# A change to a kernel

A Trainium2 kernel in raw Bass. Each change is traced through the code before it is run; then its result is given, and at the end why.

## The inputs

From the reference program:

~~~python
kernel_name = 'mk_flamingo_gated_d1_seqx_r4_bf30a1'
~~~

The reference program's inputs, by name, type and shape:

~~~text
x: float32 [16, 128, 256]
ctx_1024: float32 [16, 128, 256]
g_xattn: float32 [1]
g_ffn: float32 [1]
L0_xattn_W_reduce: float32 [256, 256]
L0_xattn_b_reduce: float32 [256]
L0_ffn_kernel: bfloat16 [256, 256]
L0_ffn_input_scale: float32 [1]
L0_ffn_kernel_scale: float32 [1]
L0_ffn_bias: bfloat16 [256]
~~~

## The kernel

This version passes the check below.

~~~python
from contextlib import ExitStack
import concourse.bass as bass
from concourse import mybir
F32 = mybir.dt.float32
BF16 = mybir.dt.bfloat16
FP8 = mybir.dt.float8e4
I32 = mybir.dt.int32
ALU = mybir.AluOpType
ACT = mybir.ActivationFunctionType
P = 128
WINDOW = 20
EPS = 1e-5
OUTSIDE = 1e30
ROUND_4_BITS = 1.5 * 2.0 ** 20
E4M3_LEAST_NORMAL = 2.0 ** -6
E4M3_LARGEST = 448.0
def flamingo_block(nc, x, x_t, ctx, ctx_t, w_t, b_col, b_row, w_ffn, bias_ffn, scalars, out):
    D = 256
    DC = D // P
    PAIR = 2 * D
    PAIRS = x.shape[1] // PAIR
    NB = 2
    assert x.shape[0] == P and PAIRS >= 8 and PAIRS % 2 == 0
    with ExitStack() as stack:
        def sb(name, shape, dt=F32):
            return stack.enter_context(nc.sbuf_tensor(name, shape, dt))
        def bank(name, shape, dt=F32):
            return stack.enter_context(nc.psum_tensor(name, shape, dt))
        def sem(name):
            return stack.enter_context(nc.semaphore(name))
        x_sb = sb("x_sb", [P, PAIRS * PAIR])
        ctx_sb = sb("ctx_sb", [P, PAIRS * PAIR])
        ctxt_sb = sb("ctxt_sb", [P, PAIRS * PAIR])
        xt_sb = sb("xt_sb", [P, 2, DC, NB, P])
        keys_sb = sb("keys_sb", [P, 2, DC, NB, P])
        neg_sb = sb("neg_sb", [P, 2, NB, P])
        probs_sb = sb("probs_sb", [P, 2, NB, P])
        probst_sb = sb("probst_sb", [P, 2, NB, P])
        normed_sb = sb("normed_sb", [P, 2, NB, DC, P], BF16)
        quant_sb = sb("quant_sb", [P, 2, NB, DC, P], FP8)
        wide_sb = sb("wide_sb", [P, 2, NB, DC, P], BF16)
        y_sb = sb("y_sb", [P, 2, NB, D], BF16)
        negmin_sb = sb("negmin_sb", [P, 2, NB])
        rowsum_sb = sb("rowsum_sb", [P, 2, NB])
        recip_sb = sb("recip_sb", [P, 2, NB])
        gate_sb = sb("gate_sb", [P, 2, NB])
        bn1_sb = sb("bn1_sb", [P, 2, NB, 6])
        mv1_sb = sb("mv1_sb", [P, 2, NB, 2])
        var1_sb = sb("var1_sb", [P, 2, NB])
        rstd1_sb = sb("rstd1_sb", [P, 2, NB])
        bn2_sb = sb("bn2_sb", [P, 2, NB, 6])
        mv2_sb = sb("mv2_sb", [P, 2, NB, 2])
        var2_sb = sb("var2_sb", [P, 2, NB])
        negmean2_sb = sb("negmean2_sb", [P, 2, NB])
        rstd2_sb = sb("rstd2_sb", [P, 2, NB])
        w_sb = sb("w_sb", [P, DC, D])
        wc_sb = sb("wc_sb", [P, DC, D])
        wstat_sb = sb("wstat_sb", [P, DC + 1, 6])
        wmean_sb = sb("wmean_sb", [P, DC + 1, 2])
        bcol_sb = sb("bcol_sb", [P, DC])
        brow_sb = sb("brow_sb", [P, D])
        bc_sb = sb("bc_sb", [P, DC])
        wf_sb = sb("wf_sb", [P, DC * D], BF16)
        wq_sb = sb("wq_sb", [P, DC, D], BF16)
        bias_sb = sb("bias_sb", [P, NB, D], BF16)
        scal_sb = sb("scal_sb", [P, 4])
        tanh_sb = sb("tanh_sb", [P, 2])
        inv_sb = sb("inv_sb", [P, 2])
        prod_sb = sb("prod_sb", [P, 1])
        half_sb = sb("half_sb", [P, NB])
        band_sb = sb("band_sb", [P, P])
        ident_sb = sb("ident_sb", [P, P])
        identb_sb = sb("identb_sb", [P, P], BF16)
        r_u = sb("r_u", [P, PAIR])
        r_m = sb("r_m", [P, PAIR])
        r_q = sb("r_q", [P, PAIR])
        keys_ps = bank("keys_ps", [P, DC, NB * P])
        scores_ps = [bank(f"scores_ps{h}", [P, 512]) for h in range(NB)]
        probst_ps = bank("probst_ps", [P, 4, P])
        attn_ps = [bank(f"attn_ps{h}", [P, 512]) for h in range(NB)]
        normedt_ps = bank("normedt_ps", [P, 2 * NB, DC, P], BF16)
        ffn_ps = bank("ffn_ps", [P, NB, D])
        x_landed = [sem("x_landed0"), sem("x_landed1")]
        xt_landed = [sem("xt_landed0"), sem("xt_landed1")]
        ctx_landed = [sem("ctx_landed0"), sem("ctx_landed1")]
        ctxt_landed = [sem("ctxt_landed0"), sem("ctxt_landed1")]
        w_landed = sem("w_landed")
        b_landed = sem("b_landed")
        scalars_landed = sem("scalars_landed")
        ffn_landed = sem("ffn_landed")
        stored = sem("stored")
        pool_step = sem("pool_step")
        consts_made = sem("consts_made")
        tanh_made = sem("tanh_made")
        inv_made = sem("inv_made")
        w_centred = sem("w_centred")
        dve_step = sem("dve_step")
        wq_made = sem("wq_made")
        keys_done = sem("keys_done")
        keys_copied = sem("keys_copied")
        scores_done = sem("scores_done")
        masked = sem("masked")
        probs_done = sem("probs_done")
        probst_done = sem("probst_done")
        probst_copied = sem("probst_copied")
        attn_done = sem("attn_done")
        recip_done = sem("recip_done")
        gate_done = sem("gate_done")
        resid_done = sem("resid_done")
        bn1_done = sem("bn1_done")
        stats1_done = sem("stats1_done")
        var1_done = sem("var1_done")
        rstd1_done = sem("rstd1_done")
        bn2_done = sem("bn2_done")
        stats2_done = sem("stats2_done")
        var2_done = sem("var2_done")
        rstd2_done = sem("rstd2_done")
        normed = sem("normed")
        normedt_done = sem("normedt_done")
        quantized = sem("quantized")
        ffn_done = sem("ffn_done")
        y_copied = sem("y_copied")
        y_biased = sem("y_biased")
        result_done = sem("result_done")
        block = stack.enter_context(nc.Block())
        def landed_count(p, parity):
            return (p - parity) * 8 + 16
        def run(engine, step, first, last, lo, hi):
            for i in range(first, lo):
                step(i, i % 2)
            for i in range(lo, hi, 2):
                step(i, lo % 2, full=True)
                step(i + 1, (lo + 1) % 2, full=True)
            for i in range(hi, last + 1):
                step(i, i % 2)
        def cols(p, start, size):
            return bass.ds(p * PAIR + start, size)
        @block.sync
        def _(sp):
            def load(p, parity, first=False):
                for dst, src, landed in ((ctxt_sb, ctx_t, ctxt_landed), (x_sb, x, x_landed), (ctx_sb, ctx, ctx_landed)):
                    if not first:
                        sp.wait_ge(landed[parity], landed_count(p - 2, parity))
                    sp.dma_start(dst[:, cols(p, 0, PAIR)], src[:, cols(p, 0, PAIR)]).then_inc(landed[parity], 16)
                    if dst is ctxt_sb:
                        if not first:
                            sp.wait_ge(scores_done, (p - 2) * NB + NB)
                        sp.dma_start(xt_sb[:, parity].rearrange("p c b r -> p (c b r)"),
                                     x_t[:, cols(p, 0, PAIR)]).then_inc(xt_landed[parity], 16)
            def store(p):
                sp.wait_ge(result_done, p * NB + NB)
                sp.dma_start(out[:, cols(p, 0, PAIR)], x_sb[:, cols(p, 0, PAIR)]).then_inc(stored, 16)
            def step(i, parity, full=False):
                if full or i + 2 < PAIRS:
                    load(i + 2, parity)
                if full or i >= 2:
                    store(i - 2)
            sp.dma_start(w_sb[:, :, :].rearrange("p c o -> p (c o)"), w_t).then_inc(w_landed, 16)
            load(0, 0, first=True)
            load(1, 1, first=True)
            run(sp, step, 0, PAIRS + 1, 2, 6)
            sp.wait_ge(stored, 16 * PAIRS)
        @block.gpsimd
        def _(pool):
            made = [0]
            def link(ins):
                made[0] += 1
                ins.then_inc(pool_step, 1)
                pool.wait_ge(pool_step, made[0])
            link(nc.gpsimd.memset(ident_sb[:, :], 0.0))
            link(nc.gpsimd.affine_select(out=ident_sb[:, :], in_=ident_sb[:, :], compare_op=ALU.not_equal, fill=1.0,
                                         base=0, pattern=[[-1, P]], channel_multiplier=1))
            link(nc.gpsimd.memset(half_sb[:, :], -0.5))
            link(nc.gpsimd.memset(band_sb[:, :], 0.0))
            link(nc.gpsimd.affine_select(out=band_sb[:, :], in_=band_sb[:, :], compare_op=ALU.is_ge, fill=OUTSIDE,
                                         base=WINDOW, pattern=[[-1, P]], channel_multiplier=1))
            link(nc.gpsimd.affine_select(out=band_sb[:, :], in_=band_sb[:, :], compare_op=ALU.is_ge, fill=OUTSIDE,
                                         base=WINDOW, pattern=[[1, P]], channel_multiplier=-1))
            nc.gpsimd.tensor_copy(identb_sb[:, :], ident_sb[:, :]).then_inc(consts_made, 1)
            def rstd1(p, s):
                pool.wait_ge(stats1_done, p * NB + NB)
                nc.gpsimd.tensor_scalar(var1_sb[:, s, :], mv1_sb[:, s, :, 1], 1.0, EPS,
                                        ALU.mult, ALU.add).then_inc(var1_done, 1)
                pool.wait_ge(var1_done, p + 1)
                nc.gpsimd.tensor_tensor(rstd1_sb[:, s, :], var1_sb[:, s, :], half_sb[:, :],
                                        ALU.pow).then_inc(rstd1_done, 1)
            def norm2(p, s):
                pool.wait_ge(stats2_done, p * NB + NB)
                nc.gpsimd.tensor_scalar(var2_sb[:, s, :], mv2_sb[:, s, :, 1], 1.0, EPS,
                                        ALU.mult, ALU.add).then_inc(var2_done, 1)
                nc.gpsimd.tensor_scalar(negmean2_sb[:, s, :], mv2_sb[:, s, :, 0], -1.0, 0.0,
                                        ALU.mult, ALU.add).then_inc(var2_done, 1)
                pool.wait_ge(var2_done, p * 2 + 2)
                nc.gpsimd.tensor_tensor(rstd2_sb[:, s, :], var2_sb[:, s, :], half_sb[:, :],
                                        ALU.pow).then_inc(rstd2_done, 1)
                pool.wait_ge(rstd2_done, p + 1)
                for h in range(NB):
                    nc.gpsimd.tensor_scalar(normed_sb[:, s, h].rearrange("p c r -> p (c r)"), x_sb[:, cols(p, h * D, D)],
                                            negmean2_sb[:, s, h:h + 1], rstd2_sb[:, s, h:h + 1],
                                            ALU.add, ALU.mult).then_inc(normed, 1)
            def step(i, parity, full=False):
                if full or 0 <= i - 1 < PAIRS:
                    norm2(i - 1, 1 - parity)
                if full or i + 1 < PAIRS:
                    rstd1(i + 1, 1 - parity)
            rstd1(0, 0)
            run(pool, step, 0, PAIRS, 2, 6)
        @block.scalar
        def _(act):
            act.dma_start(scal_sb[:, :], scalars.partition_broadcast(P)).then_inc(scalars_landed, 16)
            act.dma_start(bcol_sb[:, :], b_col).then_inc(b_landed, 16)
            act.dma_start(brow_sb[:, :], b_row.partition_broadcast(P)).then_inc(b_landed, 16)
            act.dma_start(wf_sb[:, :], w_ffn).then_inc(ffn_landed, 16)
            for h in range(NB):
                act.dma_start(bias_sb[:, h, :], bias_ffn.partition_broadcast(P)).then_inc(ffn_landed, 16)
            act.wait_ge(scalars_landed, 16)
            nc.scalar.activation(tanh_sb[:, :], scal_sb[:, 0:2], ACT.Tanh).then_inc(tanh_made, 1)
            def copy_keys(p, s):
                act.wait_ge(keys_done, p + 1)
                for c in range(DC):
                    ins = nc.scalar.activation(keys_sb[:, s, c].rearrange("p b k -> p (b k)"), keys_ps[:, c, :],
                                               ACT.Identity, bias=bc_sb[:, c:c + 1])
                ins.then_inc(keys_copied, 1)
            def softmax(p, s):
                for h in range(NB):
                    act.wait_ge(masked, p * NB + h + 1)
                    nc.scalar.activation(probs_sb[:, s, h], neg_sb[:, s, h], ACT.Exp, bias=negmin_sb[:, s, h:h + 1],
                                         scale=-1.0, accum_out=rowsum_sb[:, s, h:h + 1]).then_inc(probs_done, 1)
            def copy_probst(p, s):
                act.wait_ge(probst_done, p + 1)
                nc.scalar.copy(probst_sb[:, s], probst_ps[:, 0:NB, :]).then_inc(probst_copied, 1)
            def quantize(p, s):
                act.wait_ge(normedt_done, p + 1)
                if p is 0:
                    act.wait_ge(inv_made, 1)
                nc.scalar.activation(quant_sb[:, s].rearrange("p b c r -> p (b c r)"),
                                     normedt_ps[:, 0:NB].rearrange("p b c r -> p (b c r)"), ACT.Copy,
                                     scale=inv_sb[:, 0:1], saturate=False).then_inc(quantized, 1)
            def copy_y(p, s):
                act.wait_ge(ffn_done, p + 1)
                nc.scalar.activation(y_sb[:, s], ffn_ps[:, :, :], ACT.Copy, scale=prod_sb[:, 0:1]).then_inc(y_copied, 1)
            def step(i, parity, full=False):
                if full or i < PAIRS:
                    softmax(i, parity)
                if full or i >= 2:
                    copy_y(i - 2, parity)
                if full or i < PAIRS:
                    copy_probst(i, parity)
                if full or i + 1 < PAIRS:
                    copy_keys(i + 1, 1 - parity)
                if full or 0 <= i - 1 < PAIRS:
                    quantize(i - 1, 1 - parity)
            act.wait_ge(w_centred, 1)
            copy_keys(0, 0)
            run(act, step, 0, PAIRS + 1, 2, 6)
        @block.vector
        def _(dve):
            made = [0]
            def link(ins):
                made[0] += 1
                ins.then_inc(dve_step, 1)
                dve.wait_ge(dve_step, made[0])
            def centre_weights():
                dve.wait_ge(w_landed, 16)
                for c in range(DC):
                    nc.vector.bn_stats(wstat_sb[:, c, :], w_sb[:, c, :])
                dve.wait_ge(b_landed, 32)
                link(nc.vector.bn_stats(wstat_sb[:, DC, :], brow_sb[:, :]))
                for c in range(DC + 1):
                    ins = nc.vector.bn_aggr(wmean_sb[:, c, :], wstat_sb[:, c, :])
                link(ins)
                for c in range(DC):
                    nc.vector.tensor_scalar(wc_sb[:, c, :], w_sb[:, c, :], wmean_sb[:, c, 0:1], -1.0,
                                            ALU.subtract, ALU.mult)
                nc.vector.tensor_scalar(bc_sb[:, :], bcol_sb[:, :], wmean_sb[:, DC, 0:1], -1.0,
                                        ALU.subtract, ALU.mult).then_inc(w_centred, 1)
            def scales():
                dve.wait_ge(scalars_landed, 16)
                nc.vector.tensor_scalar(prod_sb[:, :], scal_sb[:, 2:3], scal_sb[:, 3:4], None, ALU.mult)
                link(nc.vector.reciprocal(inv_sb[:, :], scal_sb[:, 2:4]))
            def round_e4m3fn(dst, src, scale):
                link(nc.vector.tensor_scalar(r_u[:, :], src, scale, None, ALU.mult))
                link(nc.vector.tensor_scalar(r_m[:, :].bitcast(I32), r_u[:, :].bitcast(I32), 0x7F800000, None,
                                             ALU.bitwise_and))
                link(nc.vector.tensor_scalar(r_m[:, :], r_m[:, :], E4M3_LEAST_NORMAL, ROUND_4_BITS, ALU.max, ALU.mult))
                link(nc.vector.tensor_tensor(r_q[:, :], r_u[:, :], r_m[:, :], ALU.add))
                link(nc.vector.tensor_tensor(r_q[:, :], r_q[:, :], r_m[:, :], ALU.subtract))
                link(nc.vector.tensor_tensor(r_u[:, :], r_q[:, :], r_q[:, :], ALU.mult))
                link(nc.vector.tensor_scalar(r_u[:, :], r_u[:, :], E4M3_LARGEST ** 2, 3e38, ALU.is_gt, ALU.mult))
                link(nc.vector.tensor_tensor(r_u[:, :], r_u[:, :], r_u[:, :], ALU.add))
                link(nc.vector.tensor_tensor(r_u[:, :], r_u[:, :], r_u[:, :], ALU.subtract))
                return nc.vector.tensor_tensor(dst, r_q[:, :], r_u[:, :], ALU.add)
            def bn1(p, s, h):
                if h == 0:
                    dve.wait_ge(x_landed[s], landed_count(p, s))
                nc.vector.bn_stats(bn1_sb[:, s, h, :], x_sb[:, cols(p, h * D, D)]).then_inc(bn1_done, 1)
            def aggr1(p, s):
                dve.wait_ge(bn1_done, p * NB + NB)
                for h in range(NB):
                    nc.vector.bn_aggr(mv1_sb[:, s, h, :], bn1_sb[:, s, h, :]).then_inc(stats1_done, 1)
            def mask(p, s):
                dve.wait_ge(rstd1_done, p + 1)
                for h in range(NB):
                    dve.wait_ge(scores_done, p * NB + h + 1)
                    nc.vector.tensor_tensor_reduce(neg_sb[:, s, h], scores_ps[h][:, 0:P], band_sb[:, :],
                                                   rstd1_sb[:, s, h:h + 1], 3e38, ALU.add, ALU.min,
                                                   negmin_sb[:, s, h:h + 1]).then_inc(masked, 1)
            def residual(p, s):
                dve.wait_ge(gate_done, p + 1)
                for h in range(NB):
                    dve.wait_ge(attn_done, p * NB + h + 1)
                    xs = x_sb[:, cols(p, h * D, D)]
                    nc.vector.scalar_tensor_tensor(out=xs, in0=attn_ps[h][:, 0:D], scalar=gate_sb[:, s, h:h + 1], in1=xs,
                                                   op0=ALU.mult, op1=ALU.add).then_inc(resid_done, 1)
            def bn2(p, s):
                for h in range(NB):
                    dve.wait_ge(resid_done, p * NB + h + 1)
                    nc.vector.bn_stats(bn2_sb[:, s, h, :], x_sb[:, cols(p, h * D, D)]).then_inc(bn2_done, 1)
            def aggr2(p, s):
                dve.wait_ge(bn2_done, p * NB + NB)
                for h in range(NB):
                    nc.vector.bn_aggr(mv2_sb[:, s, h, :], bn2_sb[:, s, h, :]).then_inc(stats2_done, 1)
            def reciprocal(p, s):
                dve.wait_ge(probs_done, p * NB + NB)
                nc.vector.reciprocal(recip_sb[:, s, :], rowsum_sb[:, s, :]).then_inc(recip_done, 1)
            def gate(p, s):
                dve.wait_ge(recip_done, p + 1)
                nc.vector.tensor_scalar(gate_sb[:, s, :], recip_sb[:, s, :], tanh_sb[:, 0:1], None,
                                        ALU.mult).then_inc(gate_done, 1)
            def add_bias(p, s):
                dve.wait_ge(y_copied, p + 1)
                nc.vector.tensor_tensor(y_sb[:, s], y_sb[:, s], bias_sb[:, :, :], ALU.add).then_inc(y_biased, 1)
            def result(p, s):
                dve.wait_ge(y_biased, p + 1)
                for h in range(NB):
                    xs = x_sb[:, cols(p, h * D, D)]
                    nc.vector.scalar_tensor_tensor(out=xs, in0=y_sb[:, s, h], scalar=tanh_sb[:, 1:2], in1=xs,
                                                   op0=ALU.mult, op1=ALU.add).then_inc(result_done, 1)
            def step(i, parity, full=False):
                other = 1 - parity
                if full or 0 <= i - 1 < PAIRS:
                    residual(i - 1, other)
                if full or i < PAIRS:
                    mask(i, parity)
                if full or 0 <= i - 1 < PAIRS:
                    bn2(i - 1, other)
                if full or i + 1 < PAIRS:
                    bn1(i + 1, other, 0)
                if full or 0 <= i - 1 < PAIRS:
                    aggr2(i - 1, other)
                if full or i + 1 < PAIRS:
                    bn1(i + 1, other, 1)
                if full or i < PAIRS:
                    reciprocal(i, parity)
                if full or i + 1 < PAIRS:
                    aggr1(i + 1, other)
                if full or i < PAIRS:
                    gate(i, parity)
                if full or i >= 2:
                    add_bias(i - 2, parity)
                    result(i - 2, parity)
                if i is 0:
                    dve.wait_ge(ffn_landed, 48)
                    round_e4m3fn(wq_sb[:, :, :].rearrange("p c f -> p (c f)"), wf_sb[:, :],
                                 inv_sb[:, 1:2]).then_inc(wq_made, 1)
            centre_weights()
            scales()
            nc.vector.memset(r_u[:, 0:1], 0.0).then_inc(inv_made, 1)
            bn1(0, 0, 0)
            bn1(0, 0, 1)
            aggr1(0, 0)
            dve.wait_ge(tanh_made, 1)
            dve.wait_ge(consts_made, 1)
            run(dve, step, 0, PAIRS + 1, 2, 6)
        @block.tensor
        def _(pe):
            def keys(p, s, o):
                if o == 0:
                    pe.wait_ge(ctxt_landed[s], landed_count(p, s))
                    if p is not 0:
                        pe.wait_ge(keys_copied, p)
                for c in range(DC):
                    ins = nc.tensor.matmul(keys_ps[:, o, :], wc_sb[:, c, o * P:(o + 1) * P],
                                           ctxt_sb[:, cols(p, c * NB * P, NB * P)],
                                           start=(c == 0), stop=(c == DC - 1))
                if o == DC - 1:
                    ins.then_inc(keys_done, 1)
            def scores(p, s):
                pe.wait_ge(xt_landed[s], landed_count(p, s))
                pe.wait_ge(keys_copied, p + 1)
                if p is not 0:
                    pe.wait_ge(masked, p * NB)
                for h in range(NB):
                    for c in range(DC):
                        ins = nc.tensor.matmul(scores_ps[h][:, 0:P], xt_sb[:, s, c, h, :], keys_sb[:, s, c, h, :],
                                               start=(c == 0), stop=(c == DC - 1))
                    ins.then_inc(scores_done, 1)
            def transpose_probs(p, s):
                pe.wait_ge(probs_done, p * NB + NB)
                if p is not 0:
                    pe.wait_ge(probst_copied, p)
                for h in range(NB):
                    ins = nc.tensor.transpose(probst_ps[:, h, :], probs_sb[:, s, h], ident_sb[:, :])
                ins.then_inc(probst_done, 1)
            def attend(p, s):
                pe.wait_ge(ctx_landed[s], landed_count(p, s))
                pe.wait_ge(probst_copied, p + 1)
                if p is not 0:
                    pe.wait_ge(resid_done, p * NB)
                for h in range(NB):
                    nc.tensor.matmul(attn_ps[h][:, 0:D], probst_sb[:, s, h], ctx_sb[:, cols(p, h * D, D)],
                                     start=True, stop=True).then_inc(attn_done, 1)
            def transpose_normed(p, s):
                pe.wait_ge(normed, p * NB + NB)
                if p is not 0:
                    pe.wait_ge(quantized, p)
                for h in range(NB):
                    for c in range(DC):
                        ins = nc.tensor.transpose(normedt_ps[:, h, c, :], normed_sb[:, s, h, c, :], identb_sb[:, :])
                ins.then_inc(normedt_done, 1)
            def ffn(p, s):
                pe.wait_ge(quantized, p + 1)
                if p is 0:
                    pe.wait_ge(wq_made, 1)
                else:
                    pe.wait_ge(y_copied, p)
                for h in range(NB):
                    for c in range(DC):
                        ins = nc.tensor.matmul(ffn_ps[:, h, :], quant_sb[:, s, h, c, :], wq_sb[:, c, :],
                                               start=(c == 0), stop=(c == DC - 1))
                ins.then_inc(ffn_done, 1)
            def step(i, parity, full=False):
                if full or i < PAIRS:
                    scores(i, parity)
                if full or i >= 2:
                    ffn(i - 2, parity)
                if full or i + 1 < PAIRS:
                    keys(i + 1, 1 - parity, 0)
                if full or i < PAIRS:
                    transpose_probs(i, parity)
                if full or i + 1 < PAIRS:
                    keys(i + 1, 1 - parity, 1)
                if full or i < PAIRS:
                    attend(i, parity)
                if full or 0 <= i - 1 < PAIRS:
                    transpose_normed(i - 1, 1 - parity)
            pe.wait_ge(w_centred, 1)
            for o in range(DC):
                keys(0, 0, o)
            pe.wait_ge(consts_made, 1)
            run(pe, step, 0, PAIRS + 1, 2, 6)
def kernel(x, ctx_1024, g_xattn, g_ffn, L0_xattn_W_reduce, L0_xattn_b_reduce, L0_ffn_kernel, L0_ffn_input_scale,
           L0_ffn_kernel_scale, L0_ffn_bias):
    import numpy as np
    import concourse.bacc as bacc
    from concourse.bass_utils import run_bass_kernel_spmd
    x, ctx, w, wf = (np.asarray(a) for a in (x, ctx_1024, L0_xattn_W_reduce, L0_ffn_kernel))
    B, S, D = x.shape
    chunks = D // P
    def rows(a):
        return np.ascontiguousarray(a.transpose(1, 0, 2).reshape(S, B * D))
    def features(a):
        return np.ascontiguousarray(a.reshape(B // 2, 2, S, chunks, P).transpose(4, 0, 3, 1, 2).reshape(P, B * D))
    arrays = {
        "x": rows(x),
        "x_t": features(x),
        "ctx": rows(ctx),
        "ctx_t": features(ctx),
        "w_t": np.ascontiguousarray(w.T.reshape(chunks, P, D).transpose(1, 0, 2).reshape(P, chunks * D)),
        "b_col": np.ascontiguousarray(np.asarray(L0_xattn_b_reduce).reshape(chunks, P).T),
        "b_row": np.asarray(L0_xattn_b_reduce),
        "w_ffn": np.ascontiguousarray(wf.reshape(chunks, P, D).transpose(1, 0, 2).reshape(P, chunks * D)),
        "bias_ffn": np.asarray(L0_ffn_bias),
        "scalars": np.concatenate([np.asarray(a) for a in (g_xattn, g_ffn, L0_ffn_input_scale, L0_ffn_kernel_scale)]),
    }
    nc = bacc.Bacc("TRN2", target_bir_lowering=False, num_devices=1)
    args = [nc.dram_tensor(f"in_{name}", a.shape, mybir.dt.from_np(a.dtype), kind="ExternalInput").ap()
            for name, a in arrays.items()]
    out = nc.dram_tensor("out", (S, B * D), F32, kind="ExternalOutput").ap()
    flamingo_block(nc, *args, out)
    r = run_bass_kernel_spmd(nc, [{f"in_{name}": a for name, a in arrays.items()}], core_ids=[0])
    got = r.results[0]["out"]
    return np.ascontiguousarray(got.reshape(S, B, D).transpose(1, 0, 2))
~~~

## The check

Each version is built for the chip and then run in the instruction-level simulator with its race detector on. The run must end, and the outputs must be finite and agree with the reference within bounds. A version can fail by a data race, a semaphore race, a deadlock, NaN or inf, wrong values, a read of memory that it has not written, or a refusal by the build. The simulator fills memory that was never written with NaN and refuses most reads of bytes that still belong to an earlier tile.

## Change 1, to the kernel above

~~~diff
--- before.py
+++ after.py
@@ -14,7 +14,8 @@
 ROUND_4_BITS = 1.5 * 2.0 ** 20
 E4M3_LEAST_NORMAL = 2.0 ** -6
 E4M3_LARGEST = 448.0
-def flamingo_block(nc, x, x_t, ctx, ctx_t, w_t, b_col, b_row, w_ffn, bias_ffn, scalars, out):
+WARM_UP = 8
+def flamingo_block(nc, x, x_t, ctx, ctx_t, w_t, small, ffn_consts, out):
     D = 256
     DC = D // P
     PAIR = 2 * D
@@ -57,13 +58,15 @@
         wc_sb = sb("wc_sb", [P, DC, D])
         wstat_sb = sb("wstat_sb", [P, DC + 1, 6])
         wmean_sb = sb("wmean_sb", [P, DC + 1, 2])
-        bcol_sb = sb("bcol_sb", [P, DC])
-        brow_sb = sb("brow_sb", [P, D])
+        small_sb = sb("small_sb", [P, 4 + DC + D])
+        scal_sb = small_sb[:, 0:4]
+        bcol_sb = small_sb[:, 4:4 + DC]
+        brow_sb = small_sb[:, 4 + DC:4 + DC + D]
         bc_sb = sb("bc_sb", [P, DC])
-        wf_sb = sb("wf_sb", [P, DC * D], BF16)
+        ffnc_sb = sb("ffnc_sb", [P, (DC + NB) * D], BF16)
+        wf_sb = ffnc_sb[:, 0:DC * D]
+        bias_sb = ffnc_sb[:, DC * D:(DC + NB) * D].rearrange("p (b f) -> p b f", b=NB)
         wq_sb = sb("wq_sb", [P, DC, D], BF16)
-        bias_sb = sb("bias_sb", [P, NB, D], BF16)
-        scal_sb = sb("scal_sb", [P, 4])
         tanh_sb = sb("tanh_sb", [P, 2])
         inv_sb = sb("inv_sb", [P, 2])
         prod_sb = sb("prod_sb", [P, 1])
@@ -73,7 +76,9 @@
         identb_sb = sb("identb_sb", [P, P], BF16)
         r_u = sb("r_u", [P, PAIR])
         r_m = sb("r_m", [P, PAIR])
-        r_q = sb("r_q", [P, PAIR])
+        r_q = sb("r_q", [P, PAIR], BF16)
+        r_c = sb("r_c", [P, PAIR], BF16)
+        warm_sb = sb("warm_sb", [P, PAIR], BF16)
         keys_ps = bank("keys_ps", [P, DC, NB * P])
         scores_ps = [bank(f"scores_ps{h}", [P, 512]) for h in range(NB)]
         probst_ps = bank("probst_ps", [P, 4, P])
@@ -85,15 +90,16 @@
         ctx_landed = [sem("ctx_landed0"), sem("ctx_landed1")]
         ctxt_landed = [sem("ctxt_landed0"), sem("ctxt_landed1")]
         w_landed = sem("w_landed")
-        b_landed = sem("b_landed")
-        scalars_landed = sem("scalars_landed")
+        small_landed = sem("small_landed")
         ffn_landed = sem("ffn_landed")
         stored = sem("stored")
         pool_step = sem("pool_step")
         consts_made = sem("consts_made")
         tanh_made = sem("tanh_made")
-        inv_made = sem("inv_made")
+        scales_made = sem("scales_made")
         w_centred = sem("w_centred")
+        b_centred = sem("b_centred")
+        zeros_made = sem("zeros_made")
         dve_step = sem("dve_step")
         wq_made = sem("wq_made")
         keys_done = sem("keys_done")
@@ -153,12 +159,14 @@
             def step(i, parity, full=False):
                 if full or i + 2 < PAIRS:
                     load(i + 2, parity)
-                if full or i >= 2:
-                    store(i - 2)
+                if full or i >= 3:
+                    store(i - 3)
             sp.dma_start(w_sb[:, :, :].rearrange("p c o -> p (c o)"), w_t).then_inc(w_landed, 16)
+            sp.dma_start(small_sb[:, :], small).then_inc(small_landed, 16)
             load(0, 0, first=True)
+            sp.dma_start(ffnc_sb[:, :], ffn_consts).then_inc(ffn_landed, 16)
             load(1, 1, first=True)
-            run(sp, step, 0, PAIRS + 1, 2, 6)
+            run(sp, step, 0, PAIRS + 2, 3, 5)
             sp.wait_ge(stored, 16 * PAIRS)
         @block.gpsimd
         def _(pool):
@@ -207,13 +215,8 @@
             run(pool, step, 0, PAIRS, 2, 6)
         @block.scalar
         def _(act):
-            act.dma_start(scal_sb[:, :], scalars.partition_broadcast(P)).then_inc(scalars_landed, 16)
-            act.dma_start(bcol_sb[:, :], b_col).then_inc(b_landed, 16)
-            act.dma_start(brow_sb[:, :], b_row.partition_broadcast(P)).then_inc(b_landed, 16)
-            act.dma_start(wf_sb[:, :], w_ffn).then_inc(ffn_landed, 16)
-            for h in range(NB):
-                act.dma_start(bias_sb[:, h, :], bias_ffn.partition_broadcast(P)).then_inc(ffn_landed, 16)
-            act.wait_ge(scalars_landed, 16)
+            nc.scalar.preload_act_table(ACT.Exp)
+            act.wait_ge(small_landed, 16)
             nc.scalar.activation(tanh_sb[:, :], scal_sb[:, 0:2], ACT.Tanh).then_inc(tanh_made, 1)
             def copy_keys(p, s):
                 act.wait_ge(keys_done, p + 1)
@@ -232,7 +235,7 @@
             def quantize(p, s):
                 act.wait_ge(normedt_done, p + 1)
                 if p is 0:
-                    act.wait_ge(inv_made, 1)
+                    act.wait_ge(scales_made, 2)
                 nc.scalar.activation(quant_sb[:, s].rearrange("p b c r -> p (b c r)"),
                                      normedt_ps[:, 0:NB].rearrange("p b c r -> p (b c r)"), ACT.Copy,
                                      scale=inv_sb[:, 0:1], saturate=False).then_inc(quantized, 1)
@@ -243,14 +246,14 @@
                 if full or i < PAIRS:
                     softmax(i, parity)
                 if full or i >= 2:
+                    quantize(i - 2, parity)
+                if full or i < PAIRS:
+                    copy_probst(i, parity)
+                if full or i + 1 < PAIRS:
+                    copy_keys(i + 1, 1 - parity)
+                if full or i >= 2:
                     copy_y(i - 2, parity)
-                if full or i < PAIRS:
-                    copy_probst(i, parity)
-                if full or i + 1 < PAIRS:
-                    copy_keys(i + 1, 1 - parity)
-                if full or 0 <= i - 1 < PAIRS:
-                    quantize(i - 1, 1 - parity)
-            act.wait_ge(w_centred, 1)
+            act.wait_ge(b_centred, 1)
             copy_keys(0, 0)
             run(act, step, 0, PAIRS + 1, 2, 6)
         @block.vector
@@ -263,33 +266,39 @@
             def centre_weights():
                 dve.wait_ge(w_landed, 16)
                 for c in range(DC):
-                    nc.vector.bn_stats(wstat_sb[:, c, :], w_sb[:, c, :])
-                dve.wait_ge(b_landed, 32)
-                link(nc.vector.bn_stats(wstat_sb[:, DC, :], brow_sb[:, :]))
-                for c in range(DC + 1):
+                    ins = nc.vector.bn_stats(wstat_sb[:, c, :], w_sb[:, c, :])
+                link(ins)
+                for c in range(DC):
                     ins = nc.vector.bn_aggr(wmean_sb[:, c, :], wstat_sb[:, c, :])
                 link(ins)
                 for c in range(DC):
                     nc.vector.tensor_scalar(wc_sb[:, c, :], w_sb[:, c, :], wmean_sb[:, c, 0:1], -1.0,
-                                            ALU.subtract, ALU.mult)
-                nc.vector.tensor_scalar(bc_sb[:, :], bcol_sb[:, :], wmean_sb[:, DC, 0:1], -1.0,
-                                        ALU.subtract, ALU.mult).then_inc(w_centred, 1)
+                                            ALU.subtract, ALU.mult).then_inc(w_centred, 1)
+            def centre_bias():
+                dve.wait_ge(small_landed, 16)
+                link(nc.vector.bn_stats(wstat_sb[:, DC, :], brow_sb))
+                link(nc.vector.bn_aggr(wmean_sb[:, DC, :], wstat_sb[:, DC, :]))
+                nc.vector.tensor_scalar(bc_sb[:, :], bcol_sb, wmean_sb[:, DC, 0:1], -1.0,
+                                        ALU.subtract, ALU.mult).then_inc(b_centred, 1)
             def scales():
-                dve.wait_ge(scalars_landed, 16)
-                nc.vector.tensor_scalar(prod_sb[:, :], scal_sb[:, 2:3], scal_sb[:, 3:4], None, ALU.mult)
-                link(nc.vector.reciprocal(inv_sb[:, :], scal_sb[:, 2:4]))
-            def round_e4m3fn(dst, src, scale):
-                link(nc.vector.tensor_scalar(r_u[:, :], src, scale, None, ALU.mult))
+                nc.vector.tensor_scalar(prod_sb[:, :], scal_sb[:, 2:3], scal_sb[:, 3:4], None,
+                                        ALU.mult).then_inc(scales_made, 1)
+                nc.vector.reciprocal(inv_sb[:, :], scal_sb[:, 2:4]).then_inc(scales_made, 1)
+            def round_weights():
+                dve.wait_ge(ffn_landed, 16)
+                dve.wait_ge(scales_made, 2)
+                link(nc.vector.tensor_scalar(r_u[:, :], wf_sb, inv_sb[:, 1:2], None, ALU.mult))
                 link(nc.vector.tensor_scalar(r_m[:, :].bitcast(I32), r_u[:, :].bitcast(I32), 0x7F800000, None,
                                              ALU.bitwise_and))
                 link(nc.vector.tensor_scalar(r_m[:, :], r_m[:, :], E4M3_LEAST_NORMAL, ROUND_4_BITS, ALU.max, ALU.mult))
-                link(nc.vector.tensor_tensor(r_q[:, :], r_u[:, :], r_m[:, :], ALU.add))
-                link(nc.vector.tensor_tensor(r_q[:, :], r_q[:, :], r_m[:, :], ALU.subtract))
-                link(nc.vector.tensor_tensor(r_u[:, :], r_q[:, :], r_q[:, :], ALU.mult))
-                link(nc.vector.tensor_scalar(r_u[:, :], r_u[:, :], E4M3_LARGEST ** 2, 3e38, ALU.is_gt, ALU.mult))
-                link(nc.vector.tensor_tensor(r_u[:, :], r_u[:, :], r_u[:, :], ALU.add))
-                link(nc.vector.tensor_tensor(r_u[:, :], r_u[:, :], r_u[:, :], ALU.subtract))
-                return nc.vector.tensor_tensor(dst, r_q[:, :], r_u[:, :], ALU.add)
+                link(nc.vector.tensor_tensor(r_u[:, :], r_u[:, :], r_m[:, :], ALU.add))
+                link(nc.vector.tensor_tensor(r_q[:, :], r_u[:, :], r_m[:, :], ALU.subtract))
+            def spoil_overflows():
+                link(nc.vector.tensor_scalar(r_c[:, :], r_q[:, :], E4M3_LARGEST, -E4M3_LARGEST, ALU.min, ALU.max))
+                link(nc.vector.tensor_tensor(r_c[:, :], r_q[:, :], r_c[:, :], ALU.subtract))
+                link(nc.vector.tensor_scalar(r_c[:, :], r_c[:, :], 3e38, 0.0, ALU.mult, ALU.mult))
+                nc.vector.tensor_tensor(wq_sb[:, :, :].rearrange("p c f -> p (c f)"), r_q[:, :], r_c[:, :],
+                                        ALU.add).then_inc(wq_made, 1)
             def bn1(p, s, h):
                 if h == 0:
                     dve.wait_ge(x_landed[s], landed_count(p, s))
@@ -356,22 +365,23 @@
                     aggr1(i + 1, other)
                 if full or i < PAIRS:
                     gate(i, parity)
-                if full or i >= 2:
-                    add_bias(i - 2, parity)
-                    result(i - 2, parity)
+                if full or i >= 3:
+                    add_bias(i - 3, other)
+                    result(i - 3, other)
                 if i is 0:
-                    dve.wait_ge(ffn_landed, 48)
-                    round_e4m3fn(wq_sb[:, :, :].rearrange("p c f -> p (c f)"), wf_sb[:, :],
-                                 inv_sb[:, 1:2]).then_inc(wq_made, 1)
+                    round_weights()
+                if i is 1:
+                    spoil_overflows()
+            nc.vector.memset(warm_sb[:, :].bitcast(F32), 0.0).then_inc(zeros_made, 1)
             centre_weights()
+            centre_bias()
             scales()
-            nc.vector.memset(r_u[:, 0:1], 0.0).then_inc(inv_made, 1)
             bn1(0, 0, 0)
             bn1(0, 0, 1)
             aggr1(0, 0)
             dve.wait_ge(tanh_made, 1)
             dve.wait_ge(consts_made, 1)
-            run(dve, step, 0, PAIRS + 1, 2, 6)
+            run(dve, step, 0, PAIRS + 2, 3, 7)
         @block.tensor
         def _(pe):
             def keys(p, s, o):
@@ -380,6 +390,8 @@
                     if p is not 0:
                         pe.wait_ge(keys_copied, p)
                 for c in range(DC):
+                    if p is 0 and o == 0:
+                        pe.wait_ge(w_centred, c + 1)
                     ins = nc.tensor.matmul(keys_ps[:, o, :], wc_sb[:, c, o * P:(o + 1) * P],
                                            ctxt_sb[:, cols(p, c * NB * P, NB * P)],
                                            start=(c == 0), stop=(c == DC - 1))
@@ -433,18 +445,20 @@
                 if full or i < PAIRS:
                     scores(i, parity)
                 if full or i >= 2:
+                    transpose_normed(i - 2, parity)
+                if full or i + 1 < PAIRS:
+                    keys(i + 1, 1 - parity, 0)
+                if full or i < PAIRS:
+                    transpose_probs(i, parity)
+                if full or i + 1 < PAIRS:
+                    keys(i + 1, 1 - parity, 1)
+                if full or i >= 2:
                     ffn(i - 2, parity)
-                if full or i + 1 < PAIRS:
-                    keys(i + 1, 1 - parity, 0)
-                if full or i < PAIRS:
-                    transpose_probs(i, parity)
-                if full or i + 1 < PAIRS:
-                    keys(i + 1, 1 - parity, 1)
                 if full or i < PAIRS:
                     attend(i, parity)
-                if full or 0 <= i - 1 < PAIRS:
-                    transpose_normed(i - 1, 1 - parity)
-            pe.wait_ge(w_centred, 1)
+            pe.wait_ge(zeros_made, 1)
+            for _ in range(WARM_UP):
+                nc.tensor.matmul(attn_ps[0][:, 0:PAIR], warm_sb[:, 0:P], warm_sb[:, :], start=True, stop=True)
             for o in range(DC):
                 keys(0, 0, o)
             pe.wait_ge(consts_made, 1)
@@ -461,17 +475,18 @@
         return np.ascontiguousarray(a.transpose(1, 0, 2).reshape(S, B * D))
     def features(a):
         return np.ascontiguousarray(a.reshape(B // 2, 2, S, chunks, P).transpose(4, 0, 3, 1, 2).reshape(P, B * D))
+    def across(a):
+        return np.broadcast_to(np.asarray(a), (P, a.shape[0]))
     arrays = {
         "x": rows(x),
         "x_t": features(x),
         "ctx": rows(ctx),
         "ctx_t": features(ctx),
         "w_t": np.ascontiguousarray(w.T.reshape(chunks, P, D).transpose(1, 0, 2).reshape(P, chunks * D)),
-        "b_col": np.ascontiguousarray(np.asarray(L0_xattn_b_reduce).reshape(chunks, P).T),
-        "b_row": np.asarray(L0_xattn_b_reduce),
-        "w_ffn": np.ascontiguousarray(wf.reshape(chunks, P, D).transpose(1, 0, 2).reshape(P, chunks * D)),
-        "bias_ffn": np.asarray(L0_ffn_bias),
-        "scalars": np.concatenate([np.asarray(a) for a in (g_xattn, g_ffn, L0_ffn_input_scale, L0_ffn_kernel_scale)]),
+        "small": np.concatenate([*(across(a) for a in (g_xattn, g_ffn, L0_ffn_input_scale, L0_ffn_kernel_scale)),
+                                 np.asarray(L0_xattn_b_reduce).reshape(chunks, P).T, across(L0_xattn_b_reduce)], axis=1),
+        "ffn_consts": np.concatenate([wf.reshape(chunks, P, D).transpose(1, 0, 2).reshape(P, chunks * D),
+                                      across(L0_ffn_bias), across(L0_ffn_bias)], axis=1),
     }
     nc = bacc.Bacc("TRN2", target_bir_lowering=False, num_devices=1)
     args = [nc.dram_tensor(f"in_{name}", a.shape, mybir.dt.from_np(a.dtype), kind="ExternalInput").ap()
~~~

### Trace

1. Hunks in order.
- The signature takes `small` and `ffn_consts`; `WARM_UP = 8` is new.
- `small_sb` (262 fp32) holds scal, bcol and brow as views. `ffnc_sb` (1024 bf16) holds wf and bias.
- `r_q` becomes BF16; `r_c` and `warm_sb` are new.
- Semaphores: `small_landed`, `scales_made`, `b_centred` and `zeros_made` replace `b_landed`, `scalars_landed` and `inv_made`.
- SP: two constant loads are added, and the store lag goes from 2 to 3.
- ACT: table preload. Quantize lag goes from 1 to 2, and `copy_y(i - 2)` moves to the end of the step.
- DVE: centring is split, weight rounding is split over steps 0 and 1, and `add_bias`/`result` lag goes from 2 to 3.
- PE: warm-up matmuls into `attn_ps[0]`. `transpose_normed` lag goes from 1 to 2, and `ffn` moves later in the step.
- Host: the arrays are packed.

2. Packed constants. `small` columns are 1+1+1+1, then 2, then 256, matching `0:4`, `4:6`, `6:262`. `ffn_consts` is 512+256+256 = 1024 columns, matching `ffnc_sb`. One DMA per semaphore gives 16. The waits are `small_landed, 16` on ACT and DVE and `ffn_landed, 16` on DVE. `add_bias` reads `bias_sb` in DVE step 3, after `round_weights` waited in step 0 on the same engine. Closed.

3. Weight centring. `w_centred` rises once per chunk, to 2. PE waits `c + 1` for o = 0, so o = 1 follows a wait of 2. `bc_sb` is read by `copy_keys` only after `act.wait_ge(b_centred, 1)`. `prod_sb` and `inv_sb` are covered by `scales_made, 2` in `quantize(0)`, which precedes `copy_y(0)` in ACT step 2. Closed.

4. Rounding in BF16. `r_u + r_m - r_m` leaves a value of four significant bits, which bf16 holds exactly. Clamping to ±448 gives a zero difference for in-range weights, so 0 · 3e38 · 0 = 0 is added. An overflow gives infinity times 0, a NaN, as the old code also intended. Each dependent pair has a `link`. `wq_made` is raised in DVE step 1, and `ffn(0)` in PE step 2 waits for it; DVE step 1 needs no ffn result. Closed.

5. Warm-up. `warm_sb` is 512 bf16, or 256 words as F32, zeroed before `zeros_made`. The output of 512 fp32 columns is exactly one 2 KiB bank. `attend(0)` later writes the same bank with `start=True`, and the Trainium skill says matmuls start and complete in program order. No other engine reads that bank before `attn_done`. Closed. The preload call for Exp has no printed definition, so it is not judged.

6. Does the new order deadlock? Step i: PE does scores(i), then transpose_normed(i-2), which needs norm2(i-2) from pool step i-1 and so DVE aggr2 of step i-1. ACT softmax(i) needs mask(i), then quantize(i-2), then copy_probst(i), which needs transpose_probs(i), which follows transpose_normed(i-2) and keys(i+1, 0) on PE. PE `ffn(i-2)` needs quantize(i-2) and y_copied i-2 from ACT step i-1. `copy_y(i-2)` is last in ACT step i. DVE `result(i-3)` in step i needs copy_y(i-3) from ACT step i-1. No cycle appears.

7. Trip bounds, PAIRS ≥ 8. DVE `run(..., 3, 7)` unrolls i = 3..6, reaching bn1(7) and result(0..3). SP `3, 5` unrolls 3 and 4, with loads up to 6. Both run to PAIRS+2, so result(PAIRS-1) and store(PAIRS-1) occur. `stored` reaches 16·PAIRS. The parity in `result(i - 3, other)` is right, since i-3 has the opposite parity of i.

8. Slot reuse of `normed_sb` and `quant_sb`. norm2(p+2) needs attend(p+2), which follows transpose_normed(p) on PE in step p+2. quantize(p+2) needs transpose_normed(p+2) in PE step p+4, after ffn(p) in PE step p+2. `normedt_ps` is guarded by `quantized, p` and `ffn_ps` by `y_copied, p`. Closed.

9. Slot reuse of `y_sb`, two slots. Writer: `copy_y(p+2)` in ACT step p+4. Earlier accesses of that slot: `add_bias(p)` and `result(p)`, now in DVE step p+3. What orders ACT's write after `result(p)`?
ffn_done does not do so directly: ffn(p+2) ← quantize(p+2) ← normed(p+2) ← stats2_done, which comes from `aggr2(p+2)` in DVE step p+3, printed before `add_bias(i - 3, other)` of that same step.
In a middle trip, p = 2, ACT step 6 begins with softmax(6), waiting `masked` ≥ 13. mask(6) is in DVE step 6, after result(2) of step 5. ACT issues copy_y(4) after that wait, and VectorE's queue is strict FIFO by the Trainium skill. Middle trips are ordered.

10. The tail, taking PAIRS = 8. ACT step 8 has no softmax (`i < PAIRS` is false). It runs quantize(6), then copy_y(6), which writes `y_sb[:, 0]`. DVE step 7 runs residual(6), mask(7), bn2(6), aggr2(6), reciprocal(7), gate(7), then add_bias(4) and result(4), which read and write `y_sb[:, 0]`.
ACT's last wait on DVE work outside the chain is softmax(7), met by mask(7), early in DVE step 7. copy_y(6) waits ffn_done 7 ← quantized 7 ← normedt_done 7 ← normed 14 ← stats2_done 14 ← aggr2(6), also early in step 7. PE's attend(7) waits `resid_done` 14, from residual(6), earlier still. PE step 8 has no scores or attend. `recip_done` and `gate_done` are waited on only by DVE. `result_done` is waited on only by SP, and SP signals nothing to ACT, PE or pool that is used here.
So nothing orders copy_y(6) after result(4).

11. The same at the next trip: copy_y(7) in ACT step 9 writes `y_sb[:, 1]`. Its chain ends at aggr2(7) in DVE step 8, ahead of add_bias(5) and result(5) in that step. Also unordered.
With the old lag of 2, result(4) stood in DVE step 6, ahead of mask(7), so softmax(7) covered it. Result(5) stood in step 7, ahead of aggr2(7). The fault is new with the lag of 3.

12. Can timing hide it? On a usual schedule the pool, PE and ACT chain after aggr2(6) is long, and the two DVE operations may well finish first. Values would then be right, but the accesses remain unordered, which a detector of orderings reports.

13. Forecast: every other moved access closes, with no deadlock, no unwritten read and sound arithmetic. The one fault is the write of `y_sb` by the last two `copy_y` calls against `add_bias`/`result` two pairs earlier. A data race is expected in the final trips; the remaining doubt is whether the detector counts an unordered pair whose times do not overlap.

Verdict before the run: it fails with a data race (chance of passing: 22 in 100).

### Result

The version failed with a data race.

~~~text
RaceCondition: Single-core race (core 0)
WRITE(y_sb) without proper synchronization with prior op READ(y_sb) which is DVE instruction #157, but this WRITE is only synchronized with DVE instructions through #153.
Prior Instruction I-624 : DVE TensorScalarPtr wait:S[y_biased]>=5 out=[dt.float32@x_sb_set+2048:[[4096, 128], [1, 256]]] in=[dt.bfloat16@y_sb_set:[[1024, 128], [1, 256]], dt.float32@tanh_sb_set+1:[[2, 128], [1, 1]], dt.float32@x_sb_set+2048:[[4096, 128], [1, 256]]] op0=AluOpType.mult reverse0=False op1=AluOpType.add reverse1=False apply_transpose=False is_tensor_scalar_addr=False is_scalar_tensor_tensor=True is_tensor_tensor_scan=False negate_second_output=False  update:S[result_done]++1
Current Instruction I-351 : ACT Activation wait:S[ffn_done]>=7 out=[dt.bfloat16@y_sb_set:[[1024, 128], [1, 512]]] in=[dt.float32@ffn_ps_set:[[512, 128], [1, 512]], 0, dt.float32@prod_sb_set:[[1, 128], [1, 1]], 0] func=ActivationFunctionType.Copy  update:S[y_copied]++1
~~~

## Trying a fix

Step 10 found it: I-351, waiting `ffn_done` 7, is `copy_y(6)`; DVE #157, waiting `y_biased` 5, is `result(4)`'s first half, while #153 is the second `aggr2(6)`. Step 11 adds `copy_y(7)`. ACT must wait for both halves of `result(p - 2)`.

~~~diff
--- before.py
+++ after.py
@@ -241,4 +241,6 @@
                                      scale=inv_sb[:, 0:1], saturate=False).then_inc(quantized, 1)
             def copy_y(p, s):
+                if p >= 2:
+                    act.wait_ge(result_done, (p - 2) * NB + NB)
                 act.wait_ge(ffn_done, p + 1)
                 nc.scalar.activation(y_sb[:, s], ffn_ps[:, :, :], ACT.Copy, scale=prod_sb[:, 0:1]).then_inc(y_copied, 1)
~~~

`copy_y(6)` now waits for `result_done` 10 and `copy_y(7)` for 12, so both halves of the earlier `result` precede the overwrite. A deadlock is the new risk: `result(p - 2)` runs in DVE step p + 1 and needs ACT only through step p + 1, whereas `copy_y(p)` stands in ACT step p + 2. No cycle results. The lag of 3 stays; an unseen later fault remains a small doubt. Chance of passing: 93 in 100.

The patched version passed the check.

The run confirms that ordering `copy_y` after both halves of `result(p - 2)` is enough for the check; the patched version was not run on a chip. It is a cure: the lag of 3 stays. Given up is any overlap of `copy_y(6)` with `result(4)`, and of `copy_y(7)` with `result(5)`. For p = 2 to 5 the new wait adds no order, as `softmax(p + 2)` already supplies it.

## Why change 1 failed

The rule comes from the message: a WRITE must be ordered after the prior READ of the same bytes, and a wait on a chain that leaves an engine before that READ does not order it. Before the change, a `mask` that `softmax` waited for, or the `aggr2` at the root of the chain, stood behind `result`.

The Trainium skill's architecture page calls unsynced concurrent access a real hazard. Whether the chain through Pool, PE and ACT would hide it on a chip was not tested.

The trace in hindsight. Steps 9 and 10 decided it, and the distance between the message's two DVE numbers fits step 10's order. Step 13 left open whether the detector counts accesses that do not overlap in time; the report names only the missing synchronization and does not say whether these two overlapped. Step 12's claim that the chain is long was a guess about timing. Step 5 left `preload_act_table` unjudged, and the patched version keeps it and passes. Step 11's second fault, `copy_y(7)` against `result(5)`, is not named in the failing run's message; the patched version orders that pair too, since its wait there is for 12.

To carry over. When a consumer of a reused buffer slot is moved later, find for each overwrite of the slot what orders it after the last consumer. Do so in the draining trips of a software pipeline too, where waits that cover the middle trips may be absent.
